# A change to a kernel

A Trainium2 kernel in raw Bass for eight cores. Each change is traced through the code before it is run; then its result is given, and at the end why.

## The inputs

The reference program's inputs, by name, type and shape, before any split over the cores:

~~~text
L0_attn_x: float32 [8, 512, 256]
L0_attn_norm_w: float32 [256]
L0_attn_norm_b: float32 [256]
L0_attn_in_w: float32 [256, 1024]
L0_attn_in_b: float32 [1024]
L0_attn_conv_w: float32 [512, 4]
L0_attn_conv_b: float32 [512]
L0_attn_bc_w: float32 [512, 32]
L0_attn_bc_b: float32 [32]
L0_attn_dtr_w: float32 [512, 16]
L0_attn_dtr_b: float32 [16]
L0_attn_dt_w: float32 [16, 512]
L0_attn_dt_b: float32 [512]
L0_attn_out_w: float32 [512, 256]
L0_attn_out_b: float32 [256]
L0_ffn_wqkv: float32 [2, 256, 1536]
L0_ffn_q_scale: float32 [2, 64]
L0_ffn_k_scale: float32 [2, 64]
L0_ffn_wo: float32 [2, 512, 256]
L0_ffn_ln_g: float32 [2, 256]
L0_ffn_ln_b: float32 [2, 256]
L0_ffn_w1: float32 [2, 256, 1364]
L0_ffn_b1: float32 [2, 1364]
L0_ffn_w2: float32 [2, 682, 256]
L0_ffn_b2: float32 [2, 256]
L1_attn_Wq: float32 [256, 1024]
L1_attn_Wk: float32 [256, 1024]
L1_attn_Wv: float32 [256, 1024]
L1_attn_Wf: float32 [256, 1024]
L1_attn_Wb: float32 [256, 16]
L1_attn_A_log: float32 [16]
L1_attn_dt_bias: float32 [1024]
L1_attn_Wg: float32 [256, 1024]
L1_attn_bg: float32 [1024]
L1_attn_Wo: float32 [1024, 256]
L1_attn_norm_w: float32 [64]
L1_ffn_W1: float32 [1024, 256]
L1_ffn_W2: float32 [256, 1024]
L1_ffn_ln_g: float32 [256]
L1_ffn_ln_b: float32 [256]
L1_ffn_router_W: float32 [128, 256]
L1_ffn_router_b: float32 [128]
L1_ffn_raw_U: float32 [128, 256]
L1_ffn_raw_V: float32 [128, 256]
L1_ffn_gamma: float32 [1, 1, 256]
~~~

## The kernel

This version passes the check below. Parts that the changes do not touch are left out, as marked.

~~~python
from contextlib import ExitStack
import numpy as np
import concourse.bass as bass
from concourse import mybir
F32 = mybir.dt.float32
BF16 = mybir.dt.bfloat16
ACT = mybir.ActivationFunctionType
ALU = mybir.AluOpType
AX = mybir.AxisListType.X
P = 128
CORES = 8
B, L, H = 1, 512, 256
NT = L // P
HC = H // P
LN_EPS = 1e-5
INNER, NS, CONV, DTR = 512, 16, 4, 16
IC = INNER // P
DEPTH, NH, DH, WIN = 2, 8, 64, 128
FI = NH * DH
FC = FI // P
# ... lines 21 to 23 left out
QK_SCALE = 8.0
LH, LD = 16, 64
KD = LH * LD
KC = KD // P
NB, FF, TOPK, TAU, UNIT_EPS = 128, 1024, 8, 10.0, 1e-6
FFC = FF // P
def shape_constants():
    half = np.arange(0, DH, 2, dtype=np.float32)
# ... lines 32 to 37 left out
    scale = base[None, :] ** power[:, None]
    scale = np.concatenate([scale, scale], -1)
    sign = np.where(np.arange(DH) < DH // 2, -1.0, 1.0).astype(np.float32)
    cos, sin = np.cos(freqs), np.sin(freqs) * sign
    rope = np.stack([cos * scale * QK_SCALE, sin * scale * QK_SCALE, cos / scale, sin / scale])
    rope = rope.reshape(4, NT, P, DH).transpose(2, 0, 1, 3)
    i = np.arange(P)
    far = -3.0e38
    window = np.stack([np.where(i[None, :] >= i[:, None], 0.0, far), np.where(i[None, :] <= i[:, None], 0.0, far)], 1)
    after = (i[None, :] > i[:, None]).astype(np.float32)
# ... lines 48 to 61 left out
        self.banks, self.filled_sem, self.emptied_sem = banks, filled, emptied
        self.place, self.by, self.nth, count = {}, [], [], {}
        for i, (key, engine) in enumerate(products):
# ... lines 65 to 72 left out
        before = self.place[key] - len(self.banks)
# ... lines 74 to 76 left out
    def filled(self, eng, key):
        eng.wait_ge(self.filled_sem, self.place[key] + 1)
        return self.bank(key)
    def emptied(self, eng, key):
        i = self.place[key]
        eng.wait_ge(self.emptied_sem[self.by[i]], self.nth[i])
# ... lines 83 to 85 left out
        self.nc, self.next = nc, -(-nc.sbuf_base // self.ALIGN) * self.ALIGN
        self.home, self.free = {}, {}
# ... lines 88 to 98 left out
    def over(self, homes, name, shape, dt=F32):
        for before, after in zip(homes, homes[1:]):
            assert self.home[before][1] == self.home[after][0], homes
        at = self.free.get(homes[0], self.home[homes[0]][0])
        self.free[homes[0]] = at + self.size(shape, dt)
        assert self.free[homes[0]] <= self.home[homes[-1]][1], (name, homes)
        return self.place(name, shape, dt, at)
# ... lines 106 to 112 left out
    def hold(self, func):
        if func in self.SETS and self.SETS[func] != self.now:
            self.now = self.SETS[func]
            self.nc.scalar.preload_act_table_set(self.now)
class Chain:
    def __init__(self, eng, sem):
        self.eng, self.sem, self.count = eng, sem, 0
    def __call__(self, instruction):
        self.count += 1
        instruction.then_inc(self.sem, 1)
        self.eng.wait_ge(self.sem, self.count)
def split3(ap, n):
    return ap.rearrange("p (a b) -> p a b", a=n)
def spread(column, shape):
    return column.unsqueeze(2).to_broadcast(shape)
ATT = [(l, t) for l in range(DEPTH) for t in range(NT)]
PAIRS = FC
FFN_BANKS = 4
# ... lines 131 to 139 stand in the diff
assert len(POINTS) == HALVES
def score_heads(p):
# ... lines 142 to 171 left out
def stage_one(nc, ctx, block, ps, mem, w, consts):
    def sb(name, shape, dt=F32):
        return mem.new("one_" + name, shape, dt)
    def sem(name):
        return ctx.enter_context(nc.semaphore("one_" + name))
    ident = sb("ident", [P, P])[:]
    window = sb("window", [P, 2 * P], BF16)
# ... lines 179 to 181 left out
    wo = [sb(f"wo{l}", [P, FC, H]) for l in range(DEPTH)]
# ... lines 183 to 186 left out
    cols, at = {}, 0
    for name, n in (("norm_w", HC), ("norm_b", HC), ("in_b", 2 * IC), ("conv_b", IC), ("dt_b", IC),
                    ("ln_g", DEPTH * HC), ("ln_b", DEPTH * HC), ("b1", DEPTH * 2 * UC)):
        cols[name] = col[:, at:at + n]
        at += n
    conv_w = sb("conv_w", [P, IC, CONV])
# ... lines 193 to 200 stand in the diff
    xs = sb("xs", [P, NT, H])
    hT = sb("hT", [P, HC * (L + 1)])
    hT_write = hT[:, :].rearrange("p (c t) -> p c t", c=HC)[:, :, 0:L]
    qk = sb("qk", [P, 2, FI])
# ... lines 205 to 209 left out
    scales = sm[:, 2, 0, 0:2 * DEPTH * DH].rearrange("p (i l d) -> p i l d", i=2, l=DEPTH)
    hid = sb("hid", [P, UC * L])
    pT = hid[:, 0:NH * 2 * P].rearrange("p (h k q) -> p h k q", h=NH, k=2)
    u = hid[:, :].rearrange("p (f t) -> p f t", f=UC)
# ... lines 214 to 221 stand in the diff
    var = sb("var", [P, NT])
    rstd = sb("rstd", [P, NT])
    ssq = sb("ssq", [P, 2, NH])
    rnorm = sb("rnorm", [P, 2, NH])
    nmax = sb("nmax", [P, PAIRS, 2])
    rsum = sb("rsum", [P, PAIRS, 2])
    xb = sb("xb", [P, IC, L + CONV - 1])
    y = sb("y", [P, IC, L])
    xa = sb("xa", [P, IC, L])
# ... lines 231 to 237 stand in the diff
    st = sb("st", [P, 2 * SLOTS, L])
    zT = st[:, 0:HC, :]
# ... lines 240 to 246 stand in the diff
    masks_ready = sem("masks_ready")
    rope_ready = sem("rope_ready")
    setup_chain = sem("setup_chain")
    FB = Banks(block_products(), [ps[:, i, :] for i in range(FFN_BANKS)], sem("blk_filled"),
               {"act": sem("blk_act_emptied"), "dve": sem("blk_dve_emptied")})
    MB = Banks(ssm_products(), [ps[:, i, :] for i in range(FFN_BANKS, 8)], sem("ssm_filled"),
# ... lines 253 to 255 left out
    xf_ready = sem("xf_ready")
    shifted = [[sem(f"shifted_{l}_{t}") for t in range(NT)] for l in range(DEPTH)]
# ... lines 258 to 269 stand in the diff
    qk_ready = sem("qk_ready")
    smax_ready = sem("smax_ready")
# ... lines 272 to 274 left out
    conv_ready = sem("conv_ready")
    xa_ready = sem("xa_ready")
    pre_ready = sem("pre_ready")
# ... lines 278 to 283 stand in the diff
    bx_ready = sem("bx_ready")
    scanned = sem("scanned")
# ... lines 286 to 308 left out
        for part in range(2):
# ... lines 310 to 319 left out
    loads["ssm_rates"] = [
# ... lines 321 to 324 left out
        (small_b[0:NS, :], w["L0_attn_bc_b"][0:NS].unsqueeze(1)),
        (small_b[32:32 + NS, :], w["L0_attn_bc_b"][NS:2 * NS].unsqueeze(1)),
# ... lines 327 to 343 stand in the diff
    @block.sync
    def _(sp):
        with nc.allow_non_contiguous_dma(reason="per-feature vectors as columns, once"):
            for group in ORDER:
                for dst, src in loads[group]:
                    sp.dma_start(dst, src).then_inc(loaded[group], 16)
# ... lines 350 to 376 stand in the diff
            FB.filled(sp, ("down", 1, NT - 1))
            load_next(sp, "down")
    @block.tensor
    def _(pe):
# ... lines 381 to 389 left out
        def ssm_inputs():
            pe.wait_ge(opening["zn"], NT)
            for c in range(HC):
                turn(MB, ("zT", c), lambda t: zs[:, t, c * P:(c + 1) * P], NT)
            MB.emptied(pe, ("zT", HC - 1))
            loads_done(pe, "ssm_in")
            ssm_project("xb", 0)
        def ssm_project(name, first_chunk, chunks=range(IC)):
            for f in chunks:
                bank = MB.claim(pe, (name, f))
                at = (first_chunk + f) * P
                for c in range(HC):
                    last = mm(bank, in_w[:, c, at:at + P], zT[:, c, :], c == 0, c == HC - 1)
                close(last, MB)
        def ssm_rows():
            pe.wait_ge(xa_ready, IC)
            loads_done(pe, "ssm_rates")
            bank = MB.claim(pe, ("BCR",))
            for c in range(IC):
                last = mm(bank[0:64 + DTR, :], bcr_w[:, c, :], xa[:, c, :], c == 0, c == IC - 1)
            close(last, MB)
        def ssm_rates():
            MB.emptied(pe, ("BCR",))
            for c in range(IC):
                bank = MB.claim(pe, ("dt", c))
                close(mm(bank, dt_w[:, c * P:(c + 1) * P], bcr[:, 2, :], True, True), MB)
        def ssm_mean():
            bank = MB.claim(pe, ("mean",))
            pe.wait_ge(dt_ready, IC)
            for c in range(IC):
                last = mm(bank[0:NS, :], mean_w[:], dt[:, c, :], c == 0, c == IC - 1)
            close(last, MB)
        def ssm_row(point):
            j = HALF_AT.get(point)
            if j is None or j % 2 == 0 and j or j == HALVES - 1:
                return
# ... lines 426 to 431 stand in the diff
            if l:
                FB.emptied(pe, ("down", l - 1, t))
            else:
                pe.wait_ge(opening["xn"], t + 1)
            rows = xf if l else xs
# ... lines 437 to 536 left out
        def ssm_out(t):
# ... lines 538 to 540 left out
            for c in range(IC):
                last = mm(bank[:, 0:H], y[:, c, t * P:(t + 1) * P], out_w[:, c, :], False, c == IC - 1)
            close(last, FB)
# ... lines 544 to 569 stand in the diff
                if t + 1 < NT:
                    turn_qk(l, t + 1)
# ... lines 572 to 577 left out
            for f in range(EARLY):
                ffn_hidden(l, f, slice(0, L - P))
            ffn_in(l, NT - 1)
# ... lines 581 to 588 stand in the diff
            if l + 1 < DEPTH:
                n = l + 1
# ... lines 591 to 609 left out
    def _(act):
        def run(out, src, func, **kw):
            tables.hold(func)
            return nc.scalar.activation(out, src, func, **kw)
        def free(instruction, banks):
            instruction.then_inc(banks.emptied_sem["act"], 1)
        def ssm_inputs():
            loads_done(act, "ssm_in")
            for c in range(HC):
                free(run(zT[:, c, :], MB.filled(act, ("zT", c)), ACT.Identity,
                         scale=cols["norm_w"][:, c:c + 1], bias=cols["norm_b"][:, c:c + 1]), MB)
            for f in range(IC):
                free(run(xb[:, f, CONV - 1:], MB.filled(act, ("xb", f)), ACT.Identity,
# ... lines 623 to 629 stand in the diff
                free(run(xb[:, f, CONV - 1:], MB.filled(act, ("z", f)), ACT.Silu,
                         bias=cols["in_b"][:, IC + f:IC + f + 1]), MB)
        def ssm_rows():
            bank = MB.filled(act, ("BCR",))
            loads_done(act, "ssm_rates")
            for i in range(3):
# ... lines 636 to 649 stand in the diff
                i = n * IC + c
                if i == 0:
# ... lines 652 to 655 left out
                run(decay[:, i % 2, :], dt[:, c, :], ACT.Exp, scale=-(n + 1.0)).then_inc(decay_ready, 1)
        def decays(point):
            j = HALF_AT.get(point)
            if j is None:
# ... lines 660 to 668 stand in the diff
            src = FB.filled(act, ("hT", l, t))[:, 0:HC * P]
            free(run(hT_write[:, :, t * P:(t + 1) * P], split3(src, HC), ACT.Copy), FB)
# ... lines 671 to 681 stand in the diff
            for key, dst in ((("qT", l, t), qT[:]), (("kT", l, t), kT[:, (l * NT + t) % 2])):
                free(run(dst, split3(FB.filled(act, key), PAIRS), ACT.Copy), FB)
        def attention(l, t):
# ... lines 685 to 695 left out
            def take(p):
                src = FB.filled(act, ("pT", l, t, p)).rearrange("p (h k q) -> p h k q", h=2, k=2)
                k = 0 if t else 1
                first, last = score_heads(p)
                free(run(pT[:, first:last + 1:2, k:2, :], src[:, :, k:2, :], ACT.Copy), FB)
            for p in range(PAIRS):
# ... lines 702 to 735 stand in the diff
            act.wait_ge(rinv_ready, g + 1)
            for a in range(2):
                pairs = rsum[:, 2 * a:2 * a + 2, :].rearrange("p b i -> p i b")
                dst = rwide[:, 2 * a * P:2 * (a + 1) * P].rearrange("p (i b d) -> p i b d", i=2, b=2)
                last = run(dst, pairs.unsqueeze(3).to_broadcast([P, 2, 2, DH]), ACT.Copy)
            last.then_inc(rwide_ready, 1)
        def stage_two_norms():
            later.loads_done(act, "queries", "setup")
            run(later.squares, later.ubasis[:], ACT.Square, accum_out=later.unit[:, 0:1]).then_inc(later.prep["squares"], 1)
            act.wait_ge(later.prep["squares"], 1)
            run(later.squares, later.vbasis[:], ACT.Square, accum_out=later.unit[:, 1:2]).then_inc(later.prep["squares"], 1)
            run(later.rate[:], later.rate[:], ACT.Exp).then_inc(later.prep["rate_exp"], 1)
        def stage_two_decays():
            act.wait_ge(later.prep["rates"], 1)
# ... lines 750 to 756 left out
        def ffn_features(l, t):
            if t == 0:
                loads_done(act, f"ffn{l}")
            src = FB.filled(act, ("nT", l, t))
            for c in range(HC):
                at = l * HC + c
                last = run(hT_write[:, c, t * P:(t + 1) * P], src[:, c * P:(c + 1) * P], ACT.Identity,
                           scale=cols["ln_g"][:, at:at + 1], bias=cols["ln_b"][:, at:at + 1])
            free(last, FB)
        def ffn_gates(l):
            for f in range(UC):
                m = P if f < UC - 1 else LAST
                at = (2 * l + 1) * UC + f
                src = FB.filled(act, ("gate", l, f))
# ... lines 771 to 793 stand in the diff
            if l + 1 == DEPTH:
                stage_two_decays()
            if l + 1 < DEPTH:
                n = l + 1
                features(n, 0)
                decays(("ffn", l, "down"))
                square(n, 0, 0)
# ... lines 801 to 806 stand in the diff
                turned_qk(n, 0)
                decays(("layer", 1))
    @block.vector
    def _(dve):
        chain = Chain(dve, dve_chain)
        norms = [0]
        def tt(out, a, b, op):
            return nc.vector.tensor_tensor(out, a, b, op)
        def norm_statistics(src, tiles, step, ready):
            cut = slice(tiles[0], tiles[-1] + 1)
# ... lines 817 to 822 left out
            nc.vector.tensor_scalar(var[:, cut], mv[:, cut, 1], LN_EPS, None, ALU.add).then_inc(ready, 1)
        def norm_rows(src, dst, tiles, signal):
            for t in tiles:
                nc.vector.tensor_scalar(dst[:, t, :], src[:, t, :], mv[:, t, 0:1], rstd[:, t:t + 1],
# ... lines 827 to 848 stand in the diff
                nc.vector.tensor_scalar(dt[:, c, :], MB.filled(dve, ("dt", c)), cols["dt_b"][:, c:c + 1],
                                        20.0, ALU.add, ALU.min).then_inc(MB.emptied_sem["dve"], 1)
        def clip_rates():
            for c in range(IC):
                dve.wait_ge(sp_ready, c + 1)
                nc.vector.tensor_scalar(dt[:, c, :], dt[:, c, :], 0.001, 0.1, ALU.max, ALU.min)\
                    .then_inc(dt_ready, 1)
        def split_rows():
            MB.emptied(dve, ("BCR",))
            tt(bcr[:, 0, :], bcr[:, 0, :], MB.filled(dve, ("mean",))[0:NS, :], ALU.mult)\
# ... lines 859 to 868 stand in the diff
                return
            n, half = divmod(j, 2)
            slot = 2 * (j % SLOTS)
            dve.wait_ge(bx_ready, j + 1)
            for c in (2 * half, 2 * half + 1):
# ... lines 874 to 876 left out
                nc.vector.tensor_tensor_scan(s, decay[:, i % 2, :], s, 0.0, ALU.mult, ALU.add).then_inc(scanned, 1)
            crow = CB.filled(dve, ("Crow", n)).unsqueeze(1).to_broadcast([P, 2, L])
            dve.wait_ge(scanned, n * IC + 2 * half + 2)
            dst = st[:, slot:slot + 2, :] if n else y[:, 2 * half:2 * half + 2, :]
            ins = tt(dst, st[:, slot:slot + 2, :], crow, ALU.mult)
            ins.then_inc(CB.emptied_sem["dve"] if half else hc_ready, 1)
        def rotate(l, t):
            g = l * NT + t
            for i, name in enumerate("qk"):
# ... lines 886 to 888 left out
                heads = bank.rearrange("p (h d) -> p h d", h=NH)
                swapped = bank.rearrange("p (h s d) -> p h s d", h=NH, s=2)[:, :, ::-1, :]
# ... lines 891 to 910 stand in the diff
            for p in range(PAIRS):
                bank = split3(FB.filled(dve, ("s", l, t, p)), 2)
                nc.vector.tensor_reduce(nmax[:, p, :], bank[:, :, lo:], AX, ALU.max, negate=True)\
                    .then_inc(smax_ready, 1)
                if p == 1:
# ... lines 916 to 937 stand in the diff
            else:
                early = norm_starts(l, range(NT - 1))
                scans((l, t, "C"))
                norm_ends(early)
                normalize_out(l, t)
                add_rows(("wo", l, t), t)
# ... lines 944 to 957 stand in the diff
                .then_inc(later.prep["rates"], 1)
# ... lines 959 to 962 left out
        def stage_two_biases():
# ... lines 964 to 966 left out
            nc.vector.tensor_scalar(later.dtb[:], later.dtb[:], -1.0, None, ALU.mult).then_inc(later.prep["biases"], 1)
        def add_rows(key, t):
            if key == ("wo", 0, 0):
                dve.wait_ge(xf_ready, 1)
            tt(xf[:, t, :], xf[:, t, :], FB.filled(dve, key)[:, 0:H], ALU.add)\
                .then_inc(FB.emptied_sem["dve"], 1)
        def norm_starts(l, tiles):
            for t in tiles:
# ... lines 975 to 981 stand in the diff
            norm_rows(xs, xs, tiles, n_ready)
        def hidden(l, f):
# ... lines 984 to 988 left out
            FB.emptied(dve, ("gate", l, f))
# ... lines 990 to 996 stand in the diff
        for part in range(2):
# ... lines 998 to 1007 left out
        for i in range(3):
            nc.vector.tensor_copy(pick3[32 * i:32 * i + NS, :], ident[0:NS, 0:NS])
# ... lines 1010 to 1025 stand in the diff
        rotate(0, 0)
        normalize(0, 0)
        for l in range(DEPTH):
# ... lines 1029 to 1044 left out
            else:
                dve.wait_ge(x_again, 16)
                tt(xf[:], xf[:], xs[:], ALU.add).then_inc(x_added, 1)
                dve.wait_ge(x_added, 1)
                dve.wait_ge(y_added, HALVES - 2)
                for c in range(POOL_GATES, IC):
                    MB.emptied(dve, ("z", c))
                    tt(y[:, c, :], y[:, c, :], xb[:, c, CONV - 1:], ALU.mult).then_inc(gated_ready, 1)
# ... lines 1053 to 1072 stand in the diff
            pool.wait_ge(b_loaded[n % 2], 16 * (n // 2 + 1))
            if j - SLOTS >= 2:
                pool.wait_ge(y_added, j - SLOTS - 1)
            row = brow[:, n % 2, :].unsqueeze(1).to_broadcast([P, 2, L])
            nc.gpsimd.tensor_tensor(st[:, slot:slot + 2, :], row, xa[:, 2 * half:2 * half + 2, :], ALU.mult)\
                .then_inc(bx_ready, 1)
        def sums(j):
            n, half = divmod(j, 2)
# ... lines 1081 to 1089 left out
            rows = y[:, 2 * half:2 * half + 2, :]
            nc.gpsimd.tensor_tensor(rows, rows, st[:, slot:slot + 2, :], ALU.add).then_inc(y_added, 1)
        def rows(point):
            j = HALF_AT.get(point)
            if j is None:
                return
            if j == 0:
                for i in range(SLOTS):
                    inputs(i)
# ... lines 1099 to 1129 stand in the diff
            MB.emptied(pool, ("z", c))
            nc.gpsimd.tensor_tensor(y[:, c, :], y[:, c, :], xb[:, c, CONV - 1:], ALU.mult).then_inc(gated_ready, 1)
# ... lines 1132 to 1134 left out
    def add_last(dve, t):
        key = ("down", DEPTH - 1, t)
        nc.vector.tensor_tensor(xf[:, t, :], xf[:, t, :], FB.filled(dve, key)[:, 0:H], ALU.add)\
            .then_inc(FB.emptied_sem["dve"], 1)
        FB.emptied(dve, key)
    before = Tensors()
    before.ident, before.xf, before.add_last, before.tables = ident, xf, add_last, tables
# ... lines 1142 to 1173 left out
def stage_two_state(nc, ctx, mem, w, consts):
    s = Tensors()
    def over(homes, *tensors):
        homes = [home if home in mem.home else "one_" + home for home in homes]
        return [mem.over(homes, "two_" + name, *form) for name, *form in tensors]
    def sem(name):
        return ctx.enter_context(nc.semaphore("two_" + name))
# ... lines 1181 to 1184 left out
    s.neghalf, s.wb, s.rate, s.col, s.unit, s.decay_k, s.decay_all, s.one, s.tiny, s.dtb, s.bgc = over(
        ["w2_0"], ("neghalf", [P, NT]), ("wb", [P, HC, LH]), ("rate", [P, LH + LH // 2]), ("col", [P, 2 * HC + 1]),
        ("unit", [P, 4]), ("decay_k", [P, LH]), ("decay_all", [P, LH // 2]), ("one", [P, 1]), ("tiny", [P, 1]),
        ("dtb", [P, KC]), ("bgc", [P, KC]))
# ... lines 1189 to 1195 stand in the diff
    s.wg, = over(["sm"], ("wg", [P, HC, KD]))
    s.wv1, = over(["wo1"], ("wv1", [P, KD]))
    s.wo, = over(["vv", "qT"], ("wo", [P, KC, H]))
    s.w2t, s.beta, s.top, s.mass, s.kn, s.stat, s.mv, s.var, s.rstd = over(
        ["w1_1"], ("w2t", [P, FFC, H]), ("beta", [P, NT, LH]), ("top", [P, NT, TOPK]),
        ("mass", [P, 4, NT]), ("kn", [P, NT, LH]), ("stat", [P, NT, 6]), ("mv", [P, NT, 2]), ("var", [P, NT]),
        ("rstd", [P, NT]))
    s.xn, = over(["xs"], ("xn", [P, NT, H]))
    s.zn, = over(["hT"], ("zn", [P, NT, H]))
# ... lines 1205 to 1218 left out
    s.og, s.oT = over(["two_wg"], ("og", [P, KC, P]), ("oT", [P, KC, P]))
# ... lines 1220 to 1241 left out
    for half in range(2):
        part = slice(half * LD, (half + 1) * LD)
# ... lines 1244 to 1249 left out
    def loads_done(eng, *groups):
        for group in groups:
            eng.wait_ge(s.loaded[group], 16 * len(s.loads[group]))
# ... lines 1253 to 1255 left out
    s.loads_done, s.const = loads_done, const
    return s
def stage_two(nc, ctx, block, ps, before, s, result):
    ident, xi, tables = before.ident, before.xf, before.tables
    wq, wk, wf, wg, wb, wo, w1t, w2t, router = s.wq, s.wk, s.wf, s.wg, s.wb, s.wo, s.w1t, s.w2t, s.router
    wv = [s.wv0, s.wv1]
    ubasis, uT, vbasis, rb, one, tiny, neghalf, col = s.ubasis, s.uT, s.vbasis, s.rb, s.one, s.tiny, s.neghalf, s.col
    decay_s, decay_q, decay_k, decay_all = s.decay_s, s.decay_q, s.decay_k, s.decay_all
    xn, zn, xT, nT, qT, big, beta, r = s.xn, s.zn, s.xT, s.nT, s.qT, s.big, s.beta, s.r
    top, mass, k, v, vt, sqs, kn, kT, qd, sm = s.top, s.mass, s.k, s.v, s.vt, s.sqs, s.kn, s.kT, s.qd, s.sm
    og, ogg, osq, state, oT, stat, mv, var, rstd = s.og, s.ogg, s.osq, s.state, s.oT, s.stat, s.mv, s.var, s.rstd
    loads_done, const = s.loads_done, s.const
    rest = zn[:, :, 0:NB]
# ... lines 1269 to 1273 left out
    def sem(name):
        return ctx.enter_context(nc.semaphore("two_" + name))
    BK = Banks(mixer_products(), [ps[:, (FFN_BANKS + i) % 8, :] for i in range(8)], sem("filled"),
# ... lines 1277 to 1279 left out
    var_ready = sem("var_ready")
    rstd_ready = sem("rstd_ready")
# ... lines 1282 to 1481 left out
        def run(out, src, func, **kw):
            tables.hold(func)
            return nc.scalar.activation(out, src, func, **kw)
# ... lines 1485 to 1527 left out
        run(alpha, alpha, ACT.Ln, bias=one[:]).then_inc(alpha_ready, 1)
# ... lines 1529 to 1554 left out
        chain = Chain(dve, dve_chain)
        def tt(out, a, b, op):
            return nc.vector.tensor_tensor(out, a, b, op)
# ... lines 1558 to 1644 left out
        nc.vector.tensor_scalar(wo[:], wo[:], col[:, 2 * HC:2 * HC + 1], None, ALU.mult).then_inc(s.prep["wo"], 1)
# ... lines 1646 to 1660 left out
        chain(nc.vector.scalar_tensor_tensor(out=kn[:], in0=kn[:], scalar=256.0, in1=beta[:],
                                             op0=ALU.mult, op1=ALU.mult))
# ... lines 1663 to 1687 left out
        def tt(out, a, b, op):
            return nc.gpsimd.tensor_tensor(out, a, b, op)
        def by_head(ap):
            return ap.rearrange("p (h d) -> p h d", d=LD)
        def inverse_roots(tiles, count):
            cut = slice(tiles[0], tiles[-1] + 1)
            pool.wait_ge(var_ready, count)
            tt(rstd[:, cut], var[:, cut], neghalf[:, cut], ALU.pow).then_inc(rstd_ready, 1)
# ... lines 1696 to 1729 left out
def program(nc, aps, result):
    with ExitStack() as ctx:
        mem = Memory(nc)
        ps = ctx.enter_context(nc.psum_tensor("ps", [P, 8, 512], F32))
        block = ctx.enter_context(nc.Block())
        first, later = stage_one(nc, ctx, block, ps, mem, aps, aps["shape_constants"])
        stage_two(nc, ctx, block, ps, first, later, result)
def kernel(**inputs):
# ... lines 1738 to 1741 left out
    def given(name, value):
        a = np.ascontiguousarray(value)
        arrays[f"in_{name}"] = a
        aps[name] = nc.dram_tensor(f"in_{name}", a.shape, mybir.dt.from_np(a.dtype), kind="ExternalInput").ap()
    turned = {"L1_ffn_W1": "W1_turned", "L1_ffn_W2": "W2_turned", "L1_ffn_router_W": "router_turned"}
# ... lines 1747 to 1759 left out
~~~

## The check

Each version is built for the chip and then run in the instruction-level simulator with its race detector on. The run must end, and the outputs must be finite and agree with the reference within bounds. A version can fail by a data race, a semaphore race, a deadlock, NaN or inf, wrong values, a read of memory that it has not written, or a refusal by the build. The simulator fills memory that was never written with NaN and refuses most reads of bytes that still belong to an earlier tile. The race detector takes semaphore waits and drains, with what follows from them, as order. Queue order serves between TensorE's matmuls and transposes, except in the row-tile case below; on another engine it does not order a compute instruction's write after an earlier compute instruction's read, whatever the distance. It also counts as data races, when nothing orders them, two engines on one PSUM bank and 32-partition quadrant, reads included; two matmuls from different row tiles of one tiling mode into one bank and quadrant; and two Pool instructions in which different Q7 cores both read or both write the same 16 partitions, the cores being counted from each operand's start partition. A wait on an engine's compute instruction covers its earlier compute instructions. Most reads of SBUF or PSUM bytes last written under another tensor's name are refused, padding included.

## Change 1, to the kernel above

~~~diff
--- before.py
+++ after.py
@@ -131,9 +131,9 @@
 DECAY_BANK = 6
 POOL_GATES = 2
 EARLY = 1
-POINTS = [(0, NT - 1, p) for p in "ABCD"] + [("ffn", 0, p) for p in ("norm", 0, 1, 2, 3, 4, 5, "down", "next")] \
-    + [("layer", 0), ("layer", 1)] + [(1, t, p) for t in range(NT - 1) for p in "BCD"] \
-    + [(1, NT - 1, p) for p in "BC"] + [("ffn", 1, p) for p in ("norm", 0, 1, 2, 3, 4)]
+POINTS = [(0, 1, p) for p in "CD"] + [(0, t, p) for t in (2, 3) for p in "BCD"] \
+    + [("ffn", 0, p) for p in ("norm", 1, 3, 5, "down", "next")] + [("layer", 0), ("layer", 1)] \
+    + [(1, t, p) for t in range(NT) for p in "BCD"] + [("ffn", 1, p) for p in ("norm", 1, 3, 5)]
 HALF_AT = {point: j for j, point in enumerate(POINTS)}
 HALVES = 2 * NS
 SLOTS = 4
@@ -193,8 +193,8 @@
     small_b = sb("small_b", [64 + DTR, 1])
     rope = sb("rope", [P, DEPTH, 4, NT, DH])
     mean_w = sb("mean_w", [P, NS])
-    neghalf = sb("neghalf", [P, 8])
     one = sb("one", [P, 1])
+    rows_b = nc.dram_tensor("rows_b", [NS, L], F32).ap()
     zeros = sb("zeros", [1, P])
     zero_row = zeros[0:1, :]
     xf = sb("xf", [P, NT, H])
@@ -214,8 +214,8 @@
     rwide = hid[:, NH * 2 * P:NH * 2 * P + FI]
     rope_table = hid[:, 0:4 * NT * DH]
     window_table = hid[:, 4 * NT * DH:4 * NT * DH + 2 * P]
-    scratch = sb("scratch", [P, 2, L])
-    sq, turned, gl = scratch[:, 0, :], scratch[:, 1, :], scratch
+    sq = sb("scratch", [P, 2, L])
+    gl = sq
     oT = sb("oT", [P, FC, P])
     stat = sb("stat", [P, NT, 6])
     mv = sb("mv", [P, NT, 2])
@@ -231,7 +231,6 @@
     dt = sb("dt", [P, IC, L])
     bcr = sb("bcr", [NS, 3, L])
     rounded = bcr[:, 2, :].bitcast(BF16).rearrange("p (i t) -> p i t", i=2)
-    left = scratch[0:NS]
     bc3 = sb("bc3", [64 + NS, 2, L], BF16)
     pick3 = sb("pick3", [64 + NS, NS], BF16)
     brow = sb("brow", [P, 2, L])
@@ -240,7 +239,8 @@
     decay = ps[:, DECAY_BANK:DECAY_BANK + 2, :]
     bcr_w = sb("bcr_w", [P, IC, 64 + DTR])
     dt_w = sb("dt_w", [DTR, INNER])
-    rbs = sb("rbs", [P, FC, P])
+    turned = sb("turned", [P, L])
+    left = turned[0:NS, :]
     later = stage_two_state(nc, ctx, mem, w, consts)
     tables = Tables(nc)
     memset_done = sem("memset_done")
@@ -258,12 +258,12 @@
     x_again = sem("x_again")
     x_added = sem("x_added")
     dve_chain = sem("dve_chain")
-    pool_chain = sem("pool_chain")
     var_ready = sem("var_ready")
     rstd_ready = sem("rstd_ready")
     xn_ready = sem("xn_ready")
     zn_ready = sem("zn_ready")
-    opening = {name: sem("opening_" + name) for name in ("var", "rstd", "xn", "zn")}
+    opening = {name: sem("opening_" + name) for name in ("var", "xn", "zn")}
+    logs_ready = sem("logs_ready")
     sq_ready = sem("sq_ready")
     ssq_ready = sem("ssq_ready")
     rnorm_ready = sem("rnorm_ready")
@@ -278,6 +278,7 @@
     e_ready = sem("e_ready")
     sp_ready = sem("sp_ready")
     dt_ready = sem("dt_ready")
+    b_stored = sem("b_stored")
     b_loaded = [sem(f"b_loaded_{i}") for i in range(2)]
     c_split = sem("c_split")
     decay_ready = sem("decay_ready")
@@ -327,17 +328,21 @@
         (small_b[64:64 + DTR, :], w["L0_attn_dtr_b"].unsqueeze(1)),
     ]
     loads["ssm_out"] = [(out_w[:], wide(w["L0_attn_out_w"])), (w2[1][LAST + 1:LAST + 2, UC - 1], w["L0_attn_out_b"].unsqueeze(0))]
-    ORDER = ("x", "ident", "qkv0", "rope", "window", "ssm_in", "conv", "wo0", "ssm_rates", "ffn0", "qkv1", "wo1", "ffn1",
+    ORDER = ("x", "ident", "ssm_in", "conv", "qkv0", "rope", "window", "ssm_rates", "wo0", "ffn0", "qkv1", "wo1", "ffn1",
              "ssm_out")
     assert set(ORDER) == set(loads)
     loaded = {group: sem("loaded_" + group) for group in ORDER}
     def loads_done(eng, *groups):
         for group in groups:
             eng.wait_ge(loaded[group], 16 * len(loads[group]))
-    def load_row(eng, n):
+    def load_row(sp, n):
         if n >= 2:
-            eng.wait_ge(bx_ready, 2 * (n - 1))
-        eng.dma_start(brow[:, n % 2, :], bcr[n:n + 1, 0, :].unsqueeze(1).to_broadcast([1, P, L])).then_inc(b_loaded[n % 2], 16)
+            sp.wait_ge(bx_ready, 2 * (n - 1))
+        sp.dma_start(brow[:, n % 2, :], rows_b[n].partition_broadcast(P)).then_inc(b_loaded[n % 2], 16)
+    def rows_free(sp, point):
+        j = HALF_AT.get(point)
+        if j is not None and j % 2 and (j + 7) // 2 < NS:
+            load_row(sp, (j + 7) // 2)
     def load_next(sp, group):
         for dst, src in later.loads[group]:
             sp.dma_start(dst, src).then_inc(later.loaded[group], 16)
@@ -350,27 +355,44 @@
             sp.wait_ge(memset_done, 1)
             for l in range(DEPTH):
                 for t in range(NT):
+                    if (l, t) == (0, 0):
+                        MB.emptied(sp, ("mean",))
+                        sp.dma_start(rows_b, bcr[:, 0, :]).then_inc(b_stored, 16)
+                        sp.wait_ge(b_stored, 16)
+                        load_row(sp, 0)
+                        load_row(sp, 1)
+                    if (l, t) == (0, 1):
+                        load_row(sp, 2)
+                        load_row(sp, 3)
+                    rows_free(sp, (l, t, "B"))
+                    rows_free(sp, (l, t, "C"))
+                    if t < NT - 1:
+                        rows_free(sp, (l, t, "D"))
                     FB.emptied(sp, ("wo", l, t))
                     sp.dma_start(xs[:, t, 0:P], xf[:, t, 0:P]).then_inc(shifted[l][t], 16)
                     sp.dma_start(xs[1:P, t, P:H], xf[0:P - 1, t, P:H]).then_inc(shifted[l][t], 16)
                     before = xf[P - 1:P, t - 1, P:H] if t else zero_row
                     sp.dma_start(xs[0:1, t, P:H], before).then_inc(shifted[l][t], 16)
-                    if (l, t) == (0, NT - 2):
-                        MB.emptied(sp, ("mean",))
-                        load_row(sp, 0)
-                        load_row(sp, 1)
+                    if t == NT - 1:
+                        rows_free(sp, (l, t, "D"))
                     if (l, t) == (0, NT - 1):
                         FB.filled(sp, ("v", 0, NT - 1))
                         MB.filled(sp, ("dt", IC - 1))
                         load_next(sp, "queries")
+                        for point in ("norm", 1, 3, 5, "down", "next"):
+                            rows_free(sp, ("ffn", 0, point))
                         FB.filled(sp, ("down", 0, NT - 1))
                         load_next(sp, "hidden")
                         load_next(sp, "setup")
+                        for half in range(2):
+                            rows_free(sp, ("layer", half))
                     if (l, t) == (1, NT - 2):
                         FB.filled(sp, ("v", 1, NT - 1))
                         load_next(sp, "keys")
                         FB.emptied(sp, ("k", 1, NT - 1))
                         load_next(sp, "decay_gates")
+            for point in ("norm", 1, 3, 5):
+                rows_free(sp, ("ffn", 1, point))
             load_next(sp, "values_gates")
             FB.filled(sp, ("nT", DEPTH - 1, NT - 1))
             sp.dma_start(xs[:], x_rows[0]).then_inc(x_again, 16)
@@ -426,6 +448,8 @@
             n = (j + 1) // 2
             if n == 0:
                 pe.wait_ge(c_split, 1)
+            if n == 1:
+                MB.emptied(pe, ("z", IC - 1))
             bank = CB.claim(pe, ("Crow", n))
             close(mm(bank, pick3[:, n:n + 1].to_broadcast([64 + NS, P]), bc3[:, 0, :], True, True), CB)
         def features(l, t):
@@ -544,26 +568,23 @@
         loads_done(pe, "ident")
         for t in range(NT):
             features(0, t)
+        ssm_inputs()
         project(0, 0, "qkv")
-        ssm_inputs()
+        ssm_project("z", IC)
         for l in range(DEPTH):
             turn_qk(l, 0)
+            if l == 0:
+                ssm_rows()
             for t in range(NT):
                 scores(l, t)
-                ssm_row((l, t, "A"))
-                if (l, t) == (0, 1):
-                    ssm_project("z", IC, range(IC - 1, IC))
-                    ssm_rows()
+                if (l, t) == (0, 0):
+                    ssm_rates()
                 if t + 1 < NT:
                     project(l, t + 1, "qkv")
-                if (l, t) == (0, 0):
-                    ssm_project("z", IC, range(IC - 1))
-                if (l, t) == (0, 2):
-                    ssm_mean()
                 ssm_row((l, t, "B"))
                 turn_p(l, t)
-                if (l, t) == (0, 1):
-                    ssm_rates()
+                if (l, t) == (0, 0):
+                    ssm_mean()
                 turn_sums(l, t)
                 attend(l, t)
                 ssm_row((l, t, "C"))
@@ -581,8 +602,6 @@
             FB.emptied(pe, ("nT", l, NT - 1))
             for f in range(EARLY):
                 ffn_hidden(l, f, slice(L - P, L))
-            for f in range(EARLY):
-                ssm_row(("ffn", l, f))
             for f in range(EARLY, UC):
                 ffn_hidden(l, f)
                 ssm_row(("ffn", l, f))
@@ -623,7 +642,7 @@
                          bias=cols["in_b"][:, f:f + 1]), MB)
         def conv_silus():
             for f in range(IC):
-                act.wait_ge(conv_ready, (CONV - 1) * IC + f + 1)
+                act.wait_ge(conv_ready, (f + 1) * CONV)
                 run(xa[:, f, :], y[:, f, :], ACT.Silu).then_inc(xa_ready, 1)
         def gate_silus():
             for f in range(IC):
@@ -636,14 +655,36 @@
                 last = run(bcr[:, i, :], bank[32 * i:32 * i + NS, :], ACT.Identity,
                            bias=small_b[32 * i:32 * i + NS, :])
             free(last, MB)
-        def rate_exps():
+        def rate_exp(c):
+            MB.emptied(act, ("dt", c))
+            run(dt[:, c, :], dt[:, c, :], ACT.Exp).then_inc(e_ready, 1)
+        def rate_log(c):
+            act.wait_ge(e_ready, c + 1)
+            run(dt[:, c, :], dt[:, c, :], ACT.Ln, bias=one[:]).then_inc(sp_ready, 1)
+        def rates():
             for c in range(IC):
-                MB.emptied(act, ("dt", c))
-                run(dt[:, c, :], dt[:, c, :], ACT.Exp).then_inc(e_ready, 1)
-        def rate_logs():
-            for c in range(IC):
-                act.wait_ge(e_ready, c + 1)
-                run(dt[:, c, :], dt[:, c, :], ACT.Ln, bias=one[:]).then_inc(sp_ready, 1)
+                rate_exp(c)
+                if c:
+                    rate_log(c - 1)
+            rate_log(IC - 1)
+        roots = [0]
+        def inverse_root(dst, src, needed, count, ready):
+            act.wait_ge(needed, count)
+            roots[0] += 1
+            run(dst, src, ACT.Ln).then_inc(logs_ready, 1)
+            act.wait_ge(logs_ready, roots[0])
+            run(dst, dst, ACT.Exp, scale=-0.5).then_inc(ready, 1)
+        def inverse_norms(g):
+            act.wait_ge(ssq_ready, g + 1)
+            roots[0] += 1
+            run(rnorm[:], ssq[:], ACT.Ln, scale=65536.0).then_inc(logs_ready, 1)
+            act.wait_ge(logs_ready, roots[0])
+            run(rnorm[:], rnorm[:], ACT.Exp, scale=-0.5).then_inc(rnorm_ready, 1)
+        norms = [0]
+        def inverse_deviations(tiles):
+            norms[0] += 1
+            cut = slice(tiles[0], tiles[-1] + 1)
+            inverse_root(rstd[:, cut], var[:, cut], var_ready, norms[0], rstd_ready)
         def write_decays(j):
             n, half = divmod(j, 2)
             for c in (2 * half, 2 * half + 1):
@@ -660,9 +701,6 @@
                 return
             if j == 0:
                 write_decays(0)
-                load_row(act, 2)
-            if j % 2 and (j + 5) // 2 < NS:
-                load_row(act, (j + 5) // 2)
             if j + 1 < HALVES:
                 write_decays(j + 1)
         def features(l, t):
@@ -671,11 +709,11 @@
         def square(l, t, i):
             g = l * NT + t
             bank = FB.filled(act, ("qk"[i], l, t))
-            if 2 * g + i >= 1:
-                act.wait_ge(ssq_ready, 2 * g + i)
+            if g:
+                act.wait_ge(ssq_ready, g)
             if t == 0 and l and i == 0:
                 FB.emptied(act, ("up", l - 1, UC - 1))
-            run(sq, bank, ACT.Square).then_inc(sq_ready, 1)
+            run(sq[:, i, :], bank, ACT.Square).then_inc(sq_ready, 1)
         def values(l, t):
             free(run(vv[:, (l * NT + t) % 3, :], FB.filled(act, ("v", l, t)), ACT.Copy), FB)
         def turned_qk(l, t):
@@ -702,34 +740,30 @@
                 exps(p)
                 if p == 1:
                     decays((l, t, "A"))
-            if (l, t) == (0, 1):
-                ssm_rows()
+            if (l, t) == (0, 0):
+                rates()
             if t + 1 < NT:
                 square(l, t + 1, 0)
+                square(l, t + 1, 1)
                 values(l, t + 1)
             decays((l, t, "B"))
             take(0)
             take(1)
             widen_sums(g)
-            if t + 1 < NT:
-                square(l, t + 1, 1)
             take(2)
             take(3)
-            if (l, t) == (0, 1):
-                rate_exps()
+            if t + 1 < NT:
+                inverse_norms(g + 1)
+            else:
+                inverse_deviations(range(NT - 1))
             src = FB.filled(act, ("rb", l, t))
             if g:
-                FB.emptied(act, ("oT",) + ATT[g - 1])
-            free(run(rbs[:], split3(src, FC), ACT.Copy), FB)
+                FB.filled(act, ("wo",) + ATT[g - 1])
+            free(run(oT[:], split3(src, FC), ACT.Copy), FB)
             decays((l, t, "C"))
             if t + 1 < NT:
                 turned_qk(l, t + 1)
             decays((l, t, "D"))
-            if (l, t) == (0, 0):
-                conv_silus()
-                gate_silus()
-            if (l, t) == (0, 1):
-                rate_logs()
             if (l, t) == (1, 0):
                 stage_two_norms()
         def widen_sums(g):
@@ -771,23 +805,31 @@
                 if f >= 2:
                     FB.emptied(act, ("up", l, f - 2))
                 free(run(gl[0:m, f % 2, :], src[0:m, :], ACT.Gelu, bias=cols["b1"][0:m, at:at + 1]), FB)
-                if f:
+                if f % 2 == 0 and f:
                     decays(("ffn", l, f - 1))
         tables.hold(ACT.Exp)
         act.wait_ge(memset_done, 1)
+        inverse_root(rstd[:], var[:], opening["var"], 1, rstd_ready)
         for t in range(NT):
             features(0, t)
+        inverse_root(rstd[:], var[:], opening["var"], 2, rstd_ready)
+        ssm_inputs()
         square(0, 0, 0)
         square(0, 0, 1)
         values(0, 0)
-        ssm_inputs()
+        conv_silus()
+        gate_silus()
+        tables.hold(ACT.Exp)
+        inverse_norms(0)
         turned_qk(0, 0)
+        ssm_rows()
         for l in range(DEPTH):
             for t in range(NT):
                 attention(l, t)
             for t in range(NT - 1):
                 ffn_features(l, t)
             decays(("ffn", l, "norm"))
+            inverse_deviations([NT - 1])
             ffn_features(l, NT - 1)
             ffn_gates(l)
             decays(("ffn", l, UC - 1))
@@ -801,6 +843,7 @@
                 decays(("ffn", l, "next"))
                 square(n, 0, 1)
                 values(n, 0)
+                inverse_norms(n * NT)
                 for t in range(1, NT):
                     features(n, t)
                 decays(("layer", 0))
@@ -827,22 +870,19 @@
                                         ALU.subtract, ALU.mult).then_inc(signal, 1)
         def opening_norm(src, dst, signal, count):
             norm_statistics(src, range(NT), prepare, opening["var"])
-            dve.wait_ge(opening["rstd"], count)
+            dve.wait_ge(rstd_ready, count)
             norm_rows(src, dst, range(NT), signal)
-        def convolve(*taps):
-            for k in taps:
-                for f in range(IC):
-                    if k == 0:
-                        loads_done(dve, "conv")
-                        MB.emptied(dve, ("xb", f))
-                        ins = nc.vector.tensor_scalar(y[:, f, :], xb[:, f, 0:L], conv_w[:, f, 0:1],
-                                                      cols["conv_b"][:, f:f + 1], ALU.mult, ALU.add)
-                    else:
-                        dve.wait_ge(conv_ready, (k - 1) * IC + f + 1)
-                        ins = nc.vector.scalar_tensor_tensor(
-                            out=y[:, f, :], in0=xb[:, f, k:k + L], scalar=conv_w[:, f, k:k + 1],
-                            in1=y[:, f, :], op0=ALU.mult, op1=ALU.add)
-                    ins.then_inc(conv_ready, 1)
+        def convolve():
+            loads_done(dve, "conv")
+            for f in range(IC):
+                MB.emptied(dve, ("xb", f))
+                nc.vector.tensor_scalar(y[:, f, :], xb[:, f, 0:L], conv_w[:, f, 0:1], cols["conv_b"][:, f:f + 1],
+                                        ALU.mult, ALU.add).then_inc(conv_ready, 1)
+                for k in range(1, CONV):
+                    dve.wait_ge(conv_ready, f * CONV + k)
+                    nc.vector.scalar_tensor_tensor(
+                        out=y[:, f, :], in0=xb[:, f, k:k + L], scalar=conv_w[:, f, k:k + 1],
+                        in1=y[:, f, :], op0=ALU.mult, op1=ALU.add).then_inc(conv_ready, 1)
         def rate_inputs():
             loads_done(dve, "ssm_rates")
             for c in range(IC):
@@ -859,10 +899,10 @@
                 .then_inc(MB.emptied_sem["dve"], 1)
             rows, part = bcr[:, 1, :], rounded[:, 0, :]
             chain(nc.vector.tensor_copy(bc3[0:NS, 0, :], rows))
-            chain(tt(left[:, 0, :], rows, bc3[0:NS, 0, :], ALU.subtract))
-            chain(nc.vector.tensor_copy(part, left[:, 0, :]))
+            chain(tt(left, rows, bc3[0:NS, 0, :], ALU.subtract))
+            chain(nc.vector.tensor_copy(part, left))
             nc.vector.tensor_copy(bc3[32:32 + NS, 0, :], part)
-            tt(bc3[64:64 + NS, 0, :], left[:, 0, :], part, ALU.subtract).then_inc(c_split, 1)
+            tt(bc3[64:64 + NS, 0, :], left, part, ALU.subtract).then_inc(c_split, 1)
         def scans(point):
             j = HALF_AT.get(point)
             if j is None:
@@ -891,20 +931,23 @@
                 cos = rope[:, l, 2 * i, t, :].unsqueeze(1).to_broadcast([P, NH, DH])
                 sin = split3(rope[:, l, 2 * i + 1, t, :], 2).unsqueeze(1).to_broadcast([P, NH, 2, DH // 2])
                 rows = qk[:, i, :].rearrange("p (h d) -> p h d", h=NH)
+                tt(rows, heads, cos, ALU.mult)
                 dve.wait_ge(sq_ready, 2 * g + i + 1)
-                tt(rows, heads, cos, ALU.mult)
-                tt(turned.rearrange("p (h s d) -> p h s d", h=NH, s=2), swapped, sin, ALU.mult)\
+                tt(turned[:].rearrange("p (h s d) -> p h s d", h=NH, s=2), swapped, sin, ALU.mult)\
                     .then_inc(FB.emptied_sem["dve"], 1)
-                nc.vector.reduce_sum(ssq[:, i, :], sq.rearrange("p (h d) -> p h d", h=NH), AX)\
-                    .then_inc(ssq_ready, 1)
+                last = nc.vector.reduce_sum(ssq[:, i, :], sq[:, i, :].rearrange("p (h d) -> p h d", h=NH), AX)
                 FB.emptied(dve, (name, l, t))
-                chain(tt(qk[:, i, :], qk[:, i, :], turned, ALU.add))
+                if i:
+                    chain(last)
+                    nc.vector.tensor_scalar(ssq[:], ssq[:], 1e-24, None, ALU.max).then_inc(ssq_ready, 1)
+                chain(tt(qk[:, i, :], qk[:, i, :], turned[:], ALU.add))
         def normalize(l, t):
             g = l * NT + t
+            dve.wait_ge(rnorm_ready, g + 1)
             for i in range(2):
                 rows = qk[:, i, :].rearrange("p (h d) -> p h d", h=NH)
-                dve.wait_ge(rnorm_ready, 2 * g + i + 1)
-                tt(rows, rows, spread(rnorm[:, i, :], [P, NH, DH]), ALU.mult).then_inc(qk_ready, 1)
+                nc.vector.scalar_tensor_tensor(out=rows, in0=rows, scalar=256.0, in1=spread(rnorm[:, i, :], [P, NH, DH]),
+                                               op0=ALU.mult, op1=ALU.mult).then_inc(qk_ready, 1)
         def attention(l, t):
             g = l * NT + t
             lo = 0 if t else P
@@ -916,22 +959,18 @@
                     scans((l, t, "A"))
             scans((l, t, "B"))
             if (l, t) == (0, 0):
-                convolve(0)
-            if (l, t) == (0, 2):
-                clip_rates()
+                rate_inputs()
             FB.emptied(dve, ("s", l, t, PAIRS - 1))
             nc.vector.reciprocal(rsum[:], rsum[:]).then_inc(rinv_ready, 1)
+            if (l, t) == (0, 0):
+                clip_rates()
             if t + 1 < NT:
                 rotate(l, t + 1)
-            if (l, t) == (0, 1):
-                rate_inputs()
-            if (l, t) == (0, 0):
-                convolve(1)
             if t < NT - 1:
                 scans((l, t, "C"))
                 normalize(l, t + 1)
                 if (l, t) == (0, 0):
-                    convolve(2, 3)
+                    split_rows()
                 normalize_out(l, t)
                 scans((l, t, "D"))
                 add_rows(("wo", l, t), t)
@@ -944,14 +983,12 @@
                 scans((l, t, "D"))
                 scans(("ffn", l, "norm"))
                 norm_ends(norm_starts(l, range(NT - 1, NT)))
-            if (l, t) == (0, 2):
-                split_rows()
             if (l, t) == (1, 0):
                 stage_two_rates()
         def normalize_out(l, t):
             src = split3(FB.filled(dve, ("oT", l, t)), FC)
             FB.emptied(dve, ("rb", l, t))
-            tt(oT[:], src, rbs[:], ALU.mult).then_inc(FB.emptied_sem["dve"], 1)
+            tt(oT[:], src, oT[:], ALU.mult).then_inc(FB.emptied_sem["dve"], 1)
         def stage_two_rates():
             dve.wait_ge(later.prep["rate_exp"], 1)
             nc.vector.tensor_scalar(later.rate[:], later.rate[:], -1.0, -1e30, ALU.mult, ALU.max)\
@@ -975,7 +1012,7 @@
                 dve.wait_ge(shifted[l][t], 16 * 3)
             norm_statistics(xs, tiles, chain, var_ready)
             norms[0] += 1
-            return tiles, norms[0]
+            return tiles, 2 + norms[0]
         def norm_ends(begun):
             tiles, count = begun
             dve.wait_ge(rstd_ready, count)
@@ -990,7 +1027,6 @@
             nc.vector.scalar_tensor_tensor(
                 out=u[0:m, f, :], in0=bank[0:m, :], scalar=cols["b1"][0:m, at:at + 1],
                 in1=gl[0:m, f % 2, :], op0=ALU.add, op1=ALU.mult).then_inc(FB.emptied_sem["dve"], 1)
-        dve.memset(neghalf[:], -0.5)
         dve.memset(xb[:, :, 0:CONV - 1], 0.0)
         dve.memset(hT[:, L:L + 1], 0.0)
         dve.memset(zeros[:], 0.0)
@@ -1010,16 +1046,7 @@
         nc.vector.tensor_copy(ident_bf[:], ident)
         dve.wait_ge(opening["xn"], NT)
         opening_norm(xs, zs, opening["zn"], 2)
-        loads_done(dve, "rope")
-        table = rope_table.rearrange("p (k t d) -> p k t d", k=4, t=NT)
-        for l in range(DEPTH):
-            for i in range(2):
-                s = scales[:, i, l, :]
-                flip = split3(s, 2)[:, ::-1, :]
-                tt(rope[:, l, 2 * i], table[:, 2 * i], s.unsqueeze(1).to_broadcast([P, NT, DH]), ALU.mult)
-                for t in range(NT):
-                    last = tt(split3(rope[:, l, 2 * i + 1, t], 2), split3(table[:, 2 * i + 1, t], 2), flip, ALU.mult)
-        last.then_inc(rope_ready, 1)
+        convolve()
         loads_done(dve, "window")
         nc.vector.tensor_copy(window[:], window_table).then_inc(masks_ready, 1)
         dve.wait_ge(rope_ready, 1)
@@ -1053,20 +1080,19 @@
                 stage_two_biases()
     @block.gpsimd
     def _(pool):
-        norms, tiles = [0], [0]
-        def inverse_roots(first=0, last=NT):
-            norms[0] += 1
-            pool.wait_ge(var_ready, norms[0])
-            nc.gpsimd.tensor_tensor(rstd[:, first:last], var[:, first:last], neghalf[:, first:last], ALU.pow)\
-                .then_inc(rstd_ready, 1)
-        def inverse_norms(g):
-            for i in range(2):
-                pool.wait_ge(ssq_ready, 2 * g + i + 1)
-                nc.gpsimd.tensor_scalar(ssq[:, i, :], ssq[:, i, :], 1e-24, None, ALU.max)\
-                    .then_inc(pool_chain, 1)
-                pool.wait_ge(pool_chain, 2 * g + i + 1)
-                nc.gpsimd.tensor_tensor(rnorm[:, i, :], ssq[:, i, :], neghalf[:], ALU.pow)\
-                    .then_inc(rnorm_ready, 1)
+        def rope_rows():
+            loads_done(pool, "rope")
+            table = rope_table.rearrange("p (k t d) -> p k t d", k=4, t=NT)
+            for l in range(DEPTH):
+                for i in range(2):
+                    s = scales[:, i, l, :]
+                    flip = split3(s, 2)[:, ::-1, :]
+                    nc.gpsimd.tensor_tensor(rope[:, l, 2 * i], table[:, 2 * i], s.unsqueeze(1).to_broadcast([P, NT, DH]),
+                                            ALU.mult)
+                    for t in range(NT):
+                        last = nc.gpsimd.tensor_tensor(split3(rope[:, l, 2 * i + 1, t], 2),
+                                                       split3(table[:, 2 * i + 1, t], 2), flip, ALU.mult)
+            last.then_inc(rope_ready, 1)
         def inputs(j):
             n, half = divmod(j, 2)
             slot = 2 * (j % SLOTS)
@@ -1099,31 +1125,20 @@
             sums(j)
             if j + SLOTS < HALVES:
                 inputs(j + SLOTS)
-        pool.wait_ge(memset_done, 1)
-        for i in range(2):
-            pool.wait_ge(opening["var"], i + 1)
-            nc.gpsimd.tensor_tensor(rstd[:], var[:], neghalf[:, 0:NT], ALU.pow).then_inc(opening["rstd"], 1)
-        inverse_norms(0)
+        pool.wait_ge(opening["xn"], NT)
         nc.gpsimd.tensor_copy(xf[:], xs[:]).then_inc(xf_ready, 1)
+        rope_rows()
         for l in range(DEPTH):
             for t in range(NT):
-                rows((l, t, "A"))
-                rows((l, t, "B"))
-                if t + 1 < NT:
-                    inverse_norms(l * NT + t + 1)
-                else:
-                    inverse_roots(0, NT - 1)
-                rows((l, t, "C"))
-                rows((l, t, "D"))
-            inverse_roots(NT - 1, NT)
+                for part in "ABCD":
+                    rows((l, t, part))
             rows(("ffn", l, "norm"))
             for f in range(UC):
                 rows(("ffn", l, f))
             rows(("ffn", l, "down"))
             rows(("ffn", l, "next"))
-            if l == 0:
-                inverse_norms(NT)
-                for half in range(2):
+            for half in range(2):
+                if l == 0:
                     rows(("layer", half))
         pool.wait_ge(y_added, HALVES - 2)
         for c in range(POOL_GATES):
@@ -1189,7 +1204,7 @@
     s.decay_s, = over(["in_w"], ("decay_s", [P, LH, P]))
     s.decay_q, = over(["wo0"], ("decay_q", [P, LH // 2, P]))
     mem.rest("rest")
-    s.gamma, s.qd = over(["bcr_w", "dt_w", "rbs", "rest"], ("gamma", [P, H]), ("qd", [P, KC, P]))
+    s.gamma, s.qd = over(["bcr_w", "dt_w", "turned", "rest"], ("gamma", [P, H]), ("qd", [P, KC, P]))
     s.squares = s.uT[:].rearrange("p c n -> p (c n)")
     s.wk, s.wv0 = over(["wqkv1"], ("wk", [P, HC, KD]), ("wv0", [P, KD]))
     s.wf, = over(["rope"], ("wf", [P, HC, KD]))
~~~

### Trace

1. Hunks in order.
   - `POINTS` is re-listed.
   - `neghalf` and `rbs` are dropped; DRAM `rows_b` is new.
   - `sq`/`gl` become the whole `scratch`; `turned` gets its own [P, L] tensor, and `left` is rows 0:16 of it.
   - Semaphores: `pool_chain` and `opening["rstd"]` go; `logs_ready` and `b_stored` come.
   - The load order changes, and SP now loads all `brow` rows from DRAM through `rows_free`.
   - PE: `ssm_inputs`, `z`, `BCR`, `dt` and `mean` move earlier.
   - Act: `rates`, `inverse_root`, `inverse_norms` and `inverse_deviations` replace Pool's `pow`; `rb` is copied into `oT`.
   - DVE: `convolve` is one call per chunk at the start; `rotate` has its waits reordered; `normalize` is fused; `split_rows` moves.
   - Pool: takes over the rope rows and loses the roots.
   - Stage two: homes name `turned` instead of `rbs`.

2. `POINTS` count: 2 + 6 + 6 + 2 + 12 + 4 = 32 = `HALVES`, so the assert holds. Act's FFN points: `if f % 2 == 0 and f` gives f-1 = 1, 3, and `decays(("ffn", l, UC - 1))` gives 5, which matches the list if `UC` is 6. The removed PE call covered f = 0, which is no longer a point.

3. Space: `turned` is 512 fp32 = 2048 bytes per partition, and `rbs` was FC*P = 512 fp32, also 2048 bytes, in the same place after `dt_w`. The chain `["bcr_w", "dt_w", "turned", "rest"]` stays adjacent with the same size. `scratch` is unchanged in size and `neghalf` frees bytes. No space trouble follows.

4. MB order: does the moved PE work still claim products in list order? The old claims ran zT, xb, z0-2, z3, BCR, dt, mean. The new claims run zT, xb, z0-3, BCR, dt, mean, which is the same sequence. Act still empties zT, xb, z, BCR in order, and DVE still empties dt then mean. The list itself is left out, but the sequence has not moved.

5. B rows: is there a loop among SP, Pool and DVE?
   - For odd j, `rows_free` loads n = (j+7)//2 and waits `bx_ready` ≥ 2(n-1) = j+5. That count comes after Pool's `inputs(j+4)`, which runs in `rows` at point j, after DVE's scan j.
   - First trip: j=1 at (0,1,"D") loads row 4 after `bx_ready` 6. DVE runs `scans((l, t, "D"))` before `add_rows`, so SP's later wait on `wo` is consistent.
   - Middle trip: j=7 is (0,3,"D"). SP places it after the shift DMAs, and DVE scans D after `add_rows`.
   - Last trip: j=23 loads n=15; j=25 gives 16, which is refused by `< NS`.
   - Rows 0 and 1 follow `sp.wait_ge(b_stored, 16)`. DVE's `split_rows` at (0,0) precedes its `add_rows`, so SP's wait on `mean` ahead of `wo` is satisfiable.
   - No cycle appears here.

6. Inverse roots.
   - Act's two opening roots bring `rstd_ready` to 1 and 2, and later norms return `2 + norms[0]`, so the counts agree.
   - Could the second root overwrite `rstd` while `norm_rows` still reads it? It waits `opening["var"]` ≥ 2, which DVE raises only after `dve.wait_ge(opening["xn"], NT)`.
   - Ln and Exp in place are separated by `act.wait_ge(logs_ready, roots[0])`.
   - For the norms, 65536 under the root is 256, which the new `scalar=256.0` undoes.

7. `ssq` and `rnorm`: the two reductions are covered by `chain(last)` before the clamp, and the clamp raises `ssq_ready` once per tile. Act waits g+1. DVE's next reduce into `ssq` comes after its `rnorm_ready` wait in the previous `normalize`. `square` waits `ssq_ready` ≥ g before rewriting `sq`, and layer 1 also waits for the last `up`, which covers `gl`. These close.

8. `rotate` and its PSUM bank. Old order: `dve.wait_ge(sq_ready, 2 * g + i + 1)` and then `tt(rows, heads, cos, ALU.mult)`. New order: `tt(rows, heads, cos, ALU.mult)` first and the wait below it. `heads` is a view of `bank`, the bank of product (`name`, l, t). Act's `square` takes `bank = FB.filled(act, ("qk"[i], l, t))` and runs `run(sq[:, i, :], bank, ACT.Square)`. Both are reads, by two different engines, of the same 512 columns of one bank on all 128 partitions. Is there another wait that orders them?

9. First trip, g = 0, i = 0.
   - DVE comes from `convolve()`, the window copy and `dve.wait_ge(rope_ready, 1)`. `convolve` waits for Act's `("xb", f)` empties, which Act issues in `ssm_inputs()`, before `square(0, 0, 0)`. `rope_ready` is Pool's and depends on `opening["xn"]` and a load.
   - So nothing printed that DVE has waited on follows Act's Square of q. DVE's cos product is held for q only by the bank being filled, the same condition that releases Act's Square.
   - The `sq_ready` ≥ 1 wait then guards only the sin product and the reduce.

10. Middle trip, (0,0) leading to t+1 = 1: DVE waits `FB.emptied(dve, ("s", l, t, PAIRS - 1))`, takes the reciprocal, runs `clip_rates()` and enters `rotate(0, 1)`. `clip_rates` needs `sp_ready` 4 from Act's `rates()`, and Act calls `square(l, t + 1, 0)` after `rates()`. Again the Square follows everything DVE has waited for. For i = 1, the sq_ready wait of i = 0 covers the Square of q only. A last trip such as (1,3) has the same form.

11. Lines 886 to 888 are left out; they presumably obtain `bank` and guard the old rows of `qk`. A wait for the bank being filled or for PE having read `qk` would not order Act's Square. The printed `sq_ready` wait for exactly this Square comes after the read.

12. Is a read against a read a fault? The Trainium skill's PSUM page says that two different engines on one bank and 32-partition quadrant collide, ScalarE read with VectorE read included, with wrong data for the readers. The check counts it as a data race too. The Square's completion would separate them, and it is waited for one instruction too late.

13. Remaining places, briefly.
   - `oT`: Act writes it after `FB.filled(act, ("wo",) + ATT[g - 1])`, so PE has finished reading it, and DVE's in-place product waits `rb` emptied.
   - `xb` is rewritten by the z Silus after `conv_silus` has waited `conv_ready` up to 16.
   - The rope table in `hid` is read by Pool, and `rope_ready` precedes rotate, hence scores and `pT`.
   - Pool operands all start at partition 0 and lie in SBUF.
   - The bank waits for `decay` at i == 0 are left out.

14. Weighing: no build refusal and no cycle follows from the printed lines. The cos product in `rotate` reads a PSUM bank that Act's Square also reads, with no order between them from g = 0 onward, for both q and k. It lacks order on every schedule and is met at the first tile, before any wrong value could reach an output. The forecast is a data race of the PSUM-bank kind.

Verdict before the run: it fails with a data race (chance of passing: 4 in 100).

### Result

The version failed with a data race.

~~~text
PsumBankConflict: PSUM bank conflict (core 0): DVE READ(ps) and the earlier Activation READ(ps) both use PSUM bank 0, partitions 0-31, and nothing orders them: the earlier instruction is Activation instruction #15 and engine DVE is only synchronized with Activation instructions through #14.
Prior Instruction I-1442 : ACT Activation wait:S[one_blk_filled]>=5 out=[dt.float32@one_scratch_79_set:[[1024, 128], [1, 512]]] in=[dt.float32@ps_set:[[4096, 128], [1, 512]], 0, 1, 0] func=ActivationFunctionType.Square  update:S[one_sq_ready]++1
Current Instruction I-2219 : DVE TensorTensor wait:S[one_blk_filled]>=5 out=[dt.float32@one_qk_73_set:[[1024, 128], [1, 512]]] in=[dt.float32@ps_set:[[4096, 128], [1, 512]], dt.float32@one_rope_66_set:[[2048, 128], [0, 8], [1, 64]]] op=AluOpType.mult 
~~~

## Trying a fix

Steps 8 and 9 found this. DVE's I-2219 is the cos product into `one_qk`, and Activation's I-1442, its #15, is the Square of q. DVE is synchronized only through #14. The wait on `sq_ready` must precede the cos product, for both q and k.

~~~diff
--- before.py
+++ after.py
@@ -932,6 +932,6 @@
                 sin = split3(rope[:, l, 2 * i + 1, t, :], 2).unsqueeze(1).to_broadcast([P, NH, 2, DH // 2])
                 rows = qk[:, i, :].rearrange("p (h d) -> p h d", h=NH)
+                dve.wait_ge(sq_ready, 2 * g + i + 1)
                 tt(rows, heads, cos, ALU.mult)
-                dve.wait_ge(sq_ready, 2 * g + i + 1)
                 tt(turned[:].rearrange("p (h s d) -> p h s d", h=NH, s=2), swapped, sin, ALU.mult)\
                     .then_inc(FB.emptied_sem["dve"], 1)
~~~

Both products now follow Act's Square of the same bank, on every tile and for both i. The count is unchanged, and nothing waits for the cos product alone, so no cycle arises. Act needs only `ssq_ready` of the previous tile, and in layer 1 the last `up`, both of which DVE has passed. What remains is a second fault behind this first-tile one, in the moved state-space work or in left-out waits. Chance of passing: 83 in 100.

The patched version passed the check.

The run confirms that the moved wait orders both bank reads on every tile, and it shows no second fault; the patched version was not run on a chip. The patch cures the fault. It gives up the cos product's overlap with Act's Square, part of the reordering in `rotate`. In the forecast, "Act needs only `ssq_ready`" is false: `square` also waits in `FB.filled(act, ("qk"[i], l, t))`.

## Why change 1 failed

The deciding rule stands in the check and in the Trainium skill's PSUM page: two engines on one bank and 32-partition quadrant need an order, reads included. In the kernel before the change, the `sq_ready` wait stood above both of DVE's bank reads.

On a chip the harm comes if the two reads overlap: that page reports measured ScalarE-read with VectorE-read collisions, which raise `PSUM_COLLISION` and leave the readers with mostly wrong data.

The trace in hindsight. The forecast was right. Steps 8 and 9 decided it: they name the pair and the filled bank that releases both, and the message bears them out.

Step 1 is false in three places, none of them decisive: `convolve` is one call that runs chunk by chunk, not "one call per chunk"; SP loads rows 0 to 3 by direct `load_row` calls, not through `rows_free`; and `rates` replaces `rate_exps` and `rate_logs`, not Pool's `pow`.

Step 10 names its middle trip by the attention tile; read that way, "A last trip such as (1,3) has the same form" does not hold: no rotation follows (1,3), since `rotate(l, t + 1)` runs under `if t + 1 < NT`. The last is `rotate(1, 3)`, called from (1,2).

Step 11 rested on left-out lines 886 to 888; the bank wait that it presumed shows on I-2219.

The patched version's pass settles the doubts of steps 5 to 7 and 13 for the simulator only.

To carry over. When a wait is moved down past an instruction that reads or writes PSUM, check whether another engine reads or writes the same bank and quadrant and whether that wait was the only order between the two accesses.
